# A change to a kernel

A Trainium2 kernel in Tile for eight cores. Each change is traced through the code before it is run; then its result is given, and at the end why.

## The inputs

From the reference program:

~~~python
kernel_name = 'mk_sandwich_d1_jaxref_r4_9dda8c'
~~~

The reference program's inputs, by name, type and shape, before any split over the cores:

~~~text
L0_attn_x: bfloat16 [1, 4096, 256]
L0_attn_ln1_g: bfloat16 [256]
L0_attn_ln1_b: bfloat16 [256]
L0_attn_ln2_g: bfloat16 [256]
L0_attn_ln2_b: bfloat16 [256]
L0_attn_att_mix_k: bfloat16 [1, 1, 256]
L0_attn_att_mix_v: bfloat16 [1, 1, 256]
L0_attn_att_mix_r: bfloat16 [1, 1, 256]
L0_attn_time_decay: bfloat16 [256]
L0_attn_time_first: bfloat16 [256]
L0_attn_Wk: bfloat16 [256, 256]
L0_attn_Wv: bfloat16 [256, 256]
L0_attn_Wr: bfloat16 [256, 256]
L0_attn_Wo: bfloat16 [256, 256]
L0_attn_ffn_mix_k: bfloat16 [1, 1, 256]
L0_attn_ffn_mix_r: bfloat16 [1, 1, 256]
L0_attn_Wk_ffn: bfloat16 [1024, 256]
L0_attn_Wr_ffn: bfloat16 [256, 256]
L0_attn_Wv_ffn: bfloat16 [256, 1024]
L0_ffn_w1s: bfloat16 [256, 1024]
L0_ffn_w2s: bfloat16 [256, 1024]
L0_ffn_w3s: bfloat16 [1024, 256]
L0_ffn_W1: bfloat16 [8, 256, 1024]
L0_ffn_W2: bfloat16 [8, 256, 1024]
L0_ffn_W3: bfloat16 [8, 1024, 256]
L0_ffn_Wg: bfloat16 [256, 8]
~~~

## The kernel

This version passes the check below. Parts that the changes do not touch are left out, as marked.

~~~python
import numpy as np
import ml_dtypes
import concourse.bass as bass
import concourse.tile as tile
from concourse import mybir
from concourse.libnrt import PhysicalAddress, get_dma_mask_from_physical, logical_to_physical_core_id
F32 = mybir.dt.float32
BF16 = mybir.dt.bfloat16
FP16 = mybir.dt.float16
AF = mybir.ActivationFunctionType
OP = mybir.AluOpType
AX = mybir.AxisListType
NCORES = 8
T = 512
C = 256
FF = 1024
NE = 8
CAP = 96
OVF = 640
BIG = 1.0e30
def input_shard_spec():
    return {}
def _tables():
# ... lines 24 to 33 left out
    cf[:, 513:545] = np.tile(np.arange(8, dtype=np.float32) + OVF, 4)[None]
    cf[:, 545:577] = np.tile(8.0 - np.arange(8, dtype=np.float32), 4)[None]
# ... lines 36 to 48 left out
def kernel(tc, ins, outs):
    nc = tc.nc
    ET = mybir.EngineType
    FB_ENG = (ET.Activation, ET.PE, ET.DVE, ET.SP, ET.Pool)
    SKIP = "a count of 512 tokens"
    nc.scalar.preload_act_table_set("natural_log_exp_and_others")
    I = {k.replace("L0_", "").replace("attn_", ""): v[tuple(slice(None) for _ in v.shape)] for k, v in ins.items()}
# ... lines 56 to 58 left out
    V, S, G, PE = nc.vector, nc.scalar, nc.gpsimd, nc.tensor
    SYNC = mybir.DependencyInfo(mybir.DependencyClass.Sync, mybir.DependencyReason.DATA)
    NOSYNC = mybir.DependencyInfo(mybir.DependencyClass.NoSync, mybir.DependencyReason.DATA)
# ... lines 62 to 69 left out
    with ExitStack() as es:
# ... lines 71 to 77 left out
        def t(shape, dt=F32, name=None, pool=cst, **k):
            return pool.tile(shape, dt, name=name, **k)
# ... lines 80 to 106 left out
        ch = t([128, T + 256], FP16, "ch")
        wg = t([128, 2, NE], BF16, "wg")
        iotaj = cf[:, 0:513]
        ectab, wt8, slotid, ovid = cf[:, 513:545], cf[:, 545:577], cf[:, 577:585], cf[:, 585:593]
# ... lines 111 to 114 left out
        def loadw(e, pool, after=None):
# ... lines 116 to 121 left out
            for d in (nc.sync.dma_start(out=a[:], in_=s1.rearrange("(h p) f -> p h f", p=128)),
                      nc.sync.dma_start(out=b[:], in_=s2.rearrange("(h p) f -> p h f", p=128)),
                      nc.sync.dma_start(out=c[:], in_=s3.rearrange("(h p) c -> p h c", p=128))):
                if after is not None:
                    tc.add_manual_dep(d.ins, after.ins.name, SYNC, reason="the exchange goes first")
            w1.append(a); w2.append(b); w3.append(c)
        x1 = t([128, 4, C], F32, "x1", p1)
        with es1, tc.manual_schedule(engines={ET.PE, ET.Activation, ET.DVE, ET.Pool}):
# ... lines 130 to 138 left out
            wps = ps1.tile([128, 512], F32, name="wps")
            def keep_warm(n, w=512):
                for _ in range(n):
                    PE.matmul(wps[:, 0:w], lhsT=warm[:, 0:128], rhs=warm[:, 0:w], start=True, stop=True, skip_group_check=True)
            def table(name):
                S.preload_act_table_set(name)
            def psum_tr(name):
                return ps1.tile([128, 512], BF16, name=name, tag="tr", bufs=3)
            MK, MV, GN1, BN1, MR, TD, TF, GN2, BN2, FK, FR = range(11)
            prm = t([128, 2, 16], F32, "prm")
            omx = t([128, 2, 16], F32, "omx")
            msk = t([128, 2, 4], F32, "msk")
            def P(n, h):
                return prm[:, h, n:n + 1]
            def params_t(src, n, p):
                for h in range(2):
                    PE.transpose(p[:, h * 16:h * 16 + n], src[:, h * 128:(h + 1) * 128], idb[0:n, 0:n])
                return p
            def params_e(p, n0, n):
                return V.tensor_copy(prm[:, :, n0:n0 + n], p[:, 0:32].rearrange("p (h n) -> p h n", h=2)[:, :, 0:n])
            def trans_w(n):
                p = psum_tr("wtp")
                for cc in range(2):
                    for dd in range(2):
                        PE.transpose(p[:, cc * 256 + dd * 128:cc * 256 + (dd + 1) * 128], raw[n][:, dd, cc * 128:(cc + 1) * 128], idb)
                return p
            def new_w(n):
                return t([128, 2, C], BF16, n, p1)
            WA = {n: new_w("A" + n) for n in ("Wk", "Wv", "Wr", "Wr_ffn")}
            WB = {n: new_w("B" + n) for n in ("Wk", "Wv", "Wr", "Wr_ffn")}
            TW = {n: new_w("T" + n) for n in ("Wk", "Wv", "Wr", "Wo", "Wr_ffn")}
            def flat(w):
                return w[:].rearrange("p a b -> p (a b)")
# ... lines 172 to 206 left out
            V.bn_aggr(mv[0:2, 4, :], st[0:2, 4, :])
            S.activation(lnv[:, 0:5], mv[:, :, 1], AF.Ln, bias=epsc[:, 1:2], scale=1.0 + 1e-5)
            S.activation(rs1[:], lnv[:, 0:5], AF.Exp, scale=-0.5)
            S.copy(flat(TW["Wk"]), pT["Wk"][:])
            V.scalar_tensor_tensor(nb1[:], mv[:, 0:4, 0], -1.0, rs1[:, 0:4], OP.mult, OP.mult)
            S.activation(xn[:, 3, :], xb[:, 3, :], AF.Identity, bias=nb1[:, 3:4], scale=rs1[:, 3:4])
            for i in range(3):
                V.tensor_scalar(xn[:, i, :], xb[:, i, :], mv[:, i, 0:1], rs1[:, i:i + 1], OP.subtract, OP.mult)
            first = params_e(ppA, 0, 7)
            G.tensor_scalar(xnh[:], xh[:], mv[0:2, 4, 0:1], rs1[0:2, 4:5], OP.subtract, OP.mult)
            def later(d):
                tc.add_manual_dep(d.ins, first.ins.name, SYNC, reason="small loads go first")
            for n in ["Wo", "Wr_ffn"]:
                raw[n] = t([128, 2, C], BF16, "raw" + n, raww)
                later(nc.sync.dma_start(out=raw[n][:], in_=I[n].rearrange("(h p) c -> p h c", p=128)))
            later(nc.sync.dma_start(out=wg[:], in_=I["ffn_Wg"].rearrange("(h p) e -> p h e", p=128)))
            raw["Wk_ffn"] = t([128, 8, C], BF16, "rawWkf", p1)
            later(nc.sync.dma_start(out=raw["Wk_ffn"][:], in_=I["Wk_ffn"].rearrange("(h p) c -> p h c", p=128)))
# ... lines 225 to 227 left out
            loadw(0, wts, first)
            S.copy(flat(TW["Wv"]), pT["Wv"][:])
            xps = []
            for h in range(2):
# ... lines 232 to 236 left out
            tl0 = ps1.tile([128, 4], F32, name="tl0", tag="tail")
# ... lines 238 to 240 left out
            keep_warm(1)
            G.tensor_scalar(msk[:, :, 0:2], prm[:, :, GN1:BN1 + 1], tab[:, 16:17], None, OP.mult)
            S.activation(xnT[:, 0, 2:514], xps[0][:], AF.Identity, bias=P(BN1, 0), scale=P(GN1, 0))
            for cc in range(2):
                V.tensor_scalar(WA["Wk"][:, cc, :], TW["Wk"][:, cc, :], P(MK, cc), None, OP.mult)
            V.tensor_scalar(xnT[:, 1, 2:514], xps[1][:], P(GN1, 1), P(BN1, 1), OP.mult, OP.add)
            S.activation(xnT[:, 0, 0:2], tl0[:, 0:2], AF.Identity, bias=msk[:, 0, 1:2], scale=msk[:, 0, 0:1])
            V.tensor_scalar(omx[:, :, 0:7], prm[:, :, 0:7], -1.0, 1.0, OP.mult, OP.add)
            for cc in range(2):
                V.tensor_scalar(WB["Wk"][:, cc, :], TW["Wk"][:, cc, :], omx[:, cc, MK:MK + 1], None, OP.mult)
            V.tensor_scalar(xnT[:, 1, 0:2], tl0[:, 2:4], msk[:, 1, 0:1], msk[:, 1, 1:2], OP.mult, OP.add)
            for cc in range(2):
                V.tensor_scalar(WA["Wv"][:, cc, :], TW["Wv"][:, cc, :], P(MV, cc), None, OP.mult)
# ... lines 254 to 258 left out
            V.tensor_scalar(wdec[:], ewp[:], -1.0, None, OP.mult)
            S.copy(flat(TW["Wr"]), p[:])
            for cc in range(2):
                S.activation(WB["Wv"][:, cc, :], TW["Wv"][:, cc, :], AF.Copy, scale=omx[:, cc, MV:MV + 1])
            S.activation(lnv[:, 5:10], mv[:, :, 1], AF.Ln, bias=epsc[:, 0:1])
            S.activation(rs0[:], lnv[:, 5:10], AF.Exp, scale=-0.5)
            for cc in range(2):
                G.tensor_tensor(WA["Wr"][:, cc, :], TW["Wr"][:, cc, :], P(MR, cc).to_broadcast([128, C]), OP.mult)
            G.tensor_tensor(flat(WB["Wr"]), flat(TW["Wr"]), flat(WA["Wr"]), OP.subtract)
            dgh = t([128, 2, 4, 128], BF16, "dgh", wk)
            for i in range(4):
                S.activation(dgh[:, 0, i, :], idb, AF.Identity, scale=rs0[:, i:i + 1])
            kS = t([128, 2, 513], F32, "kS", wk)
            vS = t([128, 2, 513], BF16, "vS", wk)
            rS = t([128, 2, 513], F32, "rS", wk)
            ppS = t([128, 2, 513], F32, "ppS", wk)
            wj = t([128, 2, 513], F32, "wj", wk)
            st6 = t([128, 6], F32, "st6", wk)
            def proj(n, h, between=None):
                p = ps1.tile([128, 512], F32, name="pj", tag="pj", bufs=3)
                k = 0
                for W, off in ((WA[n], 2), (WB[n], 1)):
                    if off == 1 and between is not None:
                        between()
                    for cc in range(2):
                        PE.matmul(p[:], lhsT=W[:, cc, h * 128:(h + 1) * 128], rhs=xnT[:, cc, off:off + 512], start=k == 0, stop=k == 3)
                        k += 1
                return p
            def proj_tail(p, n, col):
                for h in range(2):
                    k = 0
                    for W, off in ((WA[n], 1), (WB[n], 0)):
                        for cc in range(2):
                            PE.matmul(p[:, col + h:col + h + 1], lhsT=W[:, cc, h * 128:(h + 1) * 128], rhs=xnT[:, cc, off:off + 1], start=k == 0, stop=k == 3, skip_group_check=True)
                            k += 1
            def sub_zb(h):
                G.tensor_tensor(zb[h][:, 0:512], ppS[:, h, 0:512], ppS[:, h, 1:513], OP.subtract)
            def scan_pp(h):
                V.tensor_tensor_scan(ppS[:, h, 2:513], wdec[:, h:h + 1].to_broadcast([128, 511]), pk[h][:, 0:511], kS[:, h, 0:1], OP.add, OP.max)
                if h == 0:
                    sub_zb(0)
                V.tensor_tensor(za[h][:, 1:512], pk[h][:, 0:511], ppS[:, h, 2:513], OP.subtract)
            def vcopy(h):
                S.copy(vS[:, h, 1:513], pv[h][:])
                S.copy(vS[:, h, 0:1], tl2[:, h:h + 1])
            tl1 = ps1.tile([128, 2], F32, name="tl1", tag="tail")
            pk = [proj("Wk", 0, lambda: proj_tail(tl1, "Wk", 0))]
            pk.append(proj("Wk", 1))
            V.tensor_scalar(kS[:, :, 0], tl1[:], tab[:, 16:17], tab[:, 17:18], OP.mult, OP.add)
            V.tensor_copy(ppS[:, :, 0:2], kS[:, :, 0:1].to_broadcast([128, 2, 2]))
            pv = [proj("Wv", 0)]
            tl2 = ps1.tile([128, 4], F32, name="tl2", tag="tail")
            proj_tail(tl2, "Wv", 0)
            proj_tail(tl2, "Wr", 2)
            ppB = params_t(prB, 4, psum_tr("pp_ps"))
            scan_pp(0)
            scan_pp(1)
            S.activation(ek[0][:, 0:512], za[0][:, 0:512], AF.Exp)
            vcopy(0)
            G.tensor_tensor(ekv[0][:, 0:512], ek[0][:, 0:512], vS[:, 0, 0:512], OP.mult)
            sub_zb(1)
            S.activation(zb[0][:, 0:512], zb[0][:, 0:512], AF.Exp, bias=wdec[:, 0:1])
            S.copy(kS[:, 0, 1:513], pk[0][:])
            pv.append(proj("Wv", 1))
            S.activation(ek[1][:, 0:512], za[1][:, 0:512], AF.Exp)
            vcopy(1)
            S.copy(prm[:, :, GN2:GN2 + 4], ppB[:, 0:32].rearrange("p (h n) -> p h n", h=2)[:, :, 0:4])
            G.tensor_tensor(ekv[1][:, 0:512], ek[1][:, 0:512], vS[:, 1, 0:512], OP.mult)
            S.activation(zb[1][:, 0:512], zb[1][:, 0:512], AF.Exp, bias=wdec[:, 1:2])
            S.copy(kS[:, 1, 1:513], pk[1][:])
            G.tensor_copy(rs0b[:], rs0[:])
            G.tensor_tensor(rs0l[:], rs0[:], rs0b[:], OP.subtract)
            G.tensor_copy(rs0lb[:], rs0l[:])
            G.tensor_scalar(u20[:], prm[:, :, TF], -1.0, 20.0, OP.mult, OP.add)
            for h in range(2):
                G.tensor_tensor(d0[h][:], kS[:, h, :], ppS[:, h, :], OP.subtract)
            for h in range(2):
                V.tensor_tensor_scan(bbS[:, h, 1:513], zb[h][:, 0:512], ek[h][:, 0:512], 0.0, OP.mult, OP.add)
                V.tensor_tensor_scan(aaS[:, h, 1:513], zb[h][:, 0:512], ekv[h][:, 0:512], 0.0, OP.mult, OP.add)
                if h == 0:
                    V.tensor_copy(st6[:, 4:6], ppS[:, :, 512])
            V.tensor_copy(st6[:, 0:4].rearrange("p (s h) -> p s h", s=2), abS[:, :, :, 512])
            for i in range(4):
                V.tensor_scalar(dgh[:, 1, i, :], idb, rs0l[:, i:i + 1], None, OP.mult)
            pr = [proj("Wr", h) for h in range(2)]
            for h in range(2):
                S.activation(rS[:, h, 1:513], pr[h][:], AF.Relu, bias=epsc[:, 2:3])
                S.activation(rS[:, h, 0:1], tl2[:, 2 + h:3 + h], AF.Relu, bias=epsc[:, 2:3])
            for h in range(2):
                S.activation(rS[:, h, :], rS[:, h, :], AF.Exp, scale=-1.0, bias=epsc[:, 2:3])
            for h in range(2):
                S.activation(rS[:, h, :], rS[:, h, :], AF.Ln, bias=1.0)
            WkfT = t([128, 2, FF], BF16, "WkfT", p1)
            WvfT = t([128, 8, C], BF16, "WvfT", p1)
            def wkf(k):
                cc_, g = k // 2, k % 2
                p = psum_tr("wtp2")
                for f in range(4):
                    PE.transpose(p[:, f * 128:(f + 1) * 128], raw["Wk_ffn"][:, g * 4 + f, cc_ * 128:(cc_ + 1) * 128], idb)
                return p, WkfT[:, cc_, g * 512:(g + 1) * 512]
            def wvf(g):
                p = psum_tr("wtp3")
                for f in range(2):
                    for dd in range(2):
                        PE.transpose(p[:, f * 256 + dd * 128:f * 256 + (dd + 1) * 128], raw["Wv_ffn"][:, dd, (g * 2 + f) * 128:(g * 2 + f + 1) * 128], idb)
                return p, WvfT[:, g * 2:(g + 1) * 2, :].rearrange("p a b -> p (a b)")
            pWo = trans_w("Wo")
            pWrf = trans_w("Wr_ffn")
            pkf0 = wkf(0)
            keep_warm(4)
            stp = ps1.tile([6, 128], F32, name="stp", tag="tail")
            PE.transpose(stp[:], st6[:], idf[:])
            V.tensor_copy(mine[:], stp[:])
            aoP = [ps1.tile([128, 2, C], F32, name="ao", tag="pj", bufs=3) for _ in range(2)]
            aoH = ps1.tile([1, C], F32, name="aoh", tag="pj", bufs=3)
            def ao0(i):
                for part in range(2):
                    PE.matmul(aoP[i // 2][:, i % 2, :], lhsT=dgh[:, part, i, :], rhs=xb[:, i, :], start=part == 0 and i % 2 == 0, stop=False, skip_group_check=True)
            for i in range(4):
                ao0(i)
            for part, dd in enumerate((rs0b, rs0lb)):
                PE.matmul(aoH[:], lhsT=dd[0:1, 4:5], rhs=xh[0:1, :], start=part == 0, stop=False, skip_group_check=True)
            with tc.collective(replica_groups=groups, shared_outs=[every[:]], sems=1) as cc:
                (recv,) = cc.sems
                inc = cc.remote_dma_broadcast_einops(every[:], mine[:], remote_sem=recv, repeat="R p f -> S p R f")
                cc.wait_inc(recv, inc, acquire=[every[:]])
            for q in range(2):
                G.tensor_tensor(wco[:, q, :], tab[:, 0:8], wdec[:, q:q + 1].to_broadcast([128, 8]), OP.mult)
            for q in range(2):
                G.tensor_tensor(wco[:, q, :], wco[:, q, :], tab[:, 8:16], OP.add)
            G.tensor_scalar(omx[:, :, GN2:GN2 + 4], prm[:, :, GN2:GN2 + 4], -1.0, 1.0, OP.mult, OP.add)
            G.tensor_scalar(msk[:, :, 2:4], prm[:, :, GN2:BN2 + 1], tab[:, 16:17], None, OP.mult)
            for h in range(2):
                V.tensor_scalar(d0[h][:], d0[h][:], u20[:, h:h + 1], None, OP.min)
                S.activation(ek[h][:], d0[h][:], AF.Exp, bias=P(TF, h))
            for h in range(2):
                S.activation(sr[h][:], rS[:, h, :], AF.Exp, scale=-1.0)
            S.copy(flat(TW["Wo"]), pWo[:])
            for h in range(2):
                V.scalar_tensor_tensor(wj[:, h, :], iotaj, ewp[:, h:h + 1], ppS[:, h, :], OP.mult, OP.add)
            for h in range(2):
                G.tensor_tensor(den[h][:], ek[h][:], bbS[:, h, :], OP.add)
            keep_warm(2)
            evT = ps1.tile([128, 8, 6], F32, name="evT", tag="tail")
            for r in range(8):
                PE.transpose(evT[:, r, :], every[:, r, :], idf[0:6, 0:6])
            ev4 = evT[:].rearrange("p r (s h) -> p s h r", h=2)
            got = V.tensor_tensor(Et[:, :, 0:8], ev4[:, 2], wco[:], OP.add)
            for e in range(1, 7):
                loadw(e, wts, got)
            V.tensor_tensor(num[0][:], ek[0][:], vS[:, 0, :], OP.mult)
            Pm = t([128, 2], F32, "Pm", wk)
            V.tensor_reduce(Pm[:], Et[:], axis=AX.X, op=OP.max)
            V.tensor_tensor(num[1][:], ek[1][:], vS[:, 1, :], OP.mult)
            G.tensor_tensor(num[1][:], num[1][:], aaS[:, 1, :], OP.add)
            V.tensor_tensor(Et[:, :, 0:8], Et[:, :, 0:8], Pm[:].unsqueeze(2).to_broadcast([128, 2, 8]), OP.subtract)
            S.activation(Et[:, :, 0:8], Et[:, :, 0:8], AF.Exp)
            rw = t([128, 2, 513], BF16, "rw", p1)
            for h in range(2):
                V.tensor_scalar(wj[:, h, :], wj[:, h, :], Pm[:, h:h + 1], 22.0, OP.subtract, OP.min)
                S.activation(ek[h][:], wj[:, h, :], AF.Exp)
            GAB = t([128, 2, 2, 8], F32, "GAB", wk)
            for s in range(2):
                V.tensor_tensor(GAB[:, s], ev4[:, s], Et[:, :, 0:8], OP.mult)
            AB0 = t([128, 2, 2], F32, "AB0", wk)
            V.tensor_reduce(AB0[:], GAB[:], axis=AX.X, op=OP.add)
            pk1 = wkf(1)
            keep_warm(13)
            for h in range(2):
                V.tensor_tensor(den[h][:], den[h][:], ek[h][:], OP.mult)
                S.activation(za[h][:], den[h][:], AF.Ln, bias=AB0[:, 1, h:h + 1])
            V.tensor_tensor(num[0][:], num[0][:], aaS[:, 0, :], OP.add)
            for h in range(2):
                S.activation(den[h][:], za[h][:], AF.Exp, scale=-1.0)
                (G if h else V).tensor_tensor(num[h][:], num[h][:], ek[h][:], OP.mult)
            for h in range(2):
                V.scalar_tensor_tensor(num[h][:], num[h][:], AB0[:, 0, h:h + 1], sr[h][:], OP.add, OP.mult)
            for h in range(2):
                V.tensor_tensor(rw[:, h, :], num[h][:], den[h][:], OP.mult)
            S.copy(flat(TW["Wr_ffn"]), pWrf[:])
            S.copy(pkf0[1], pkf0[0][:])
            V.tensor_copy(pk1[1], pk1[0][:])
            for cc in range(2):
                G.tensor_tensor(WA["Wr_ffn"][:, cc, :], TW["Wr_ffn"][:, cc, :], P(FR, cc).to_broadcast([128, C]), OP.mult)
            G.tensor_tensor(flat(WB["Wr_ffn"]), flat(TW["Wr_ffn"]), flat(WA["Wr_ffn"]), OP.subtract)
            wgc = t([128, 2, NE], F32, "wgc")
            mv2 = t([128, 5, 2], F32, "mv2", p1)
            V.memset(mv2[:, 4, :], 1.0)
            rs2 = t([128, 5], F32, "rs2", p1)
            nb2 = t([128, 5], F32, "nb2", p1)
            ln2v = t([128, 5], F32, "ln2v", p1)
            xn2 = t([128, 4, C], BF16, "xn2", p1)
            xn2h = t([1, C], BF16, "xn2h", p1)
            def ao1(i, d):
                js = slice(0, 1) if i == 4 else slice(1 + i * 128, 1 + (i + 1) * 128)
                o = aoH[:] if i == 4 else aoP[i // 2][:, i % 2, :]
                PE.matmul(o, lhsT=rw[:, d, js], rhs=TW["Wo"][:, d, :], start=False, stop=d == 1, skip_group_check=True)
            def stats2(i):
                n = 1 if i == 4 else 128
                V.bn_stats(st2[0:n, i, :], aoH[:] if i == 4 else aoP[i // 2][:, i % 2, :])
            def aggr2(i):
                n = 1 if i == 4 else 128
                V.bn_aggr(mv2[0:n, i, :], st2[0:n, i, :])
            def std2(a, b):
                S.activation(ln2v[:, a:b], mv2[:, a:b, 1], AF.Ln, bias=epsc[:, 0:1])
                S.activation(rs2[:, a:b], ln2v[:, a:b], AF.Exp, scale=-0.5)
            for d in range(2):
                for i in range(4):
                    ao1(i, d)
            for d in range(2):
                ao1(4, d)
            wgs = ps1.tile([128, NE], F32, name="wgs", tag="tail")
            for h in range(2):
                PE.matmul(wgs[:], lhsT=oneb, rhs=wg[:, h, :], start=h == 0, stop=h == 1)
            pk2 = wkf(2)
            pv0 = wvf(0)
            pk3 = wkf(3)
            keep_warm(5)
            stats2(0)
            stats2(1)
            aggr2(0)
            aggr2(1)
            std2(0, 2)
            S.copy(pk2[1], pk2[0][:])
            stats2(2)
            stats2(3)
            stats2(4)
            aggr2(2)
            aggr2(3)
            aggr2(4)
            std2(2, 5)
            V.scalar_tensor_tensor(nb2[:, 0:2], mv2[:, 0:2, 0], -1.0, rs2[:, 0:2], OP.mult, OP.mult)
            V.tensor_scalar(pv0[1], pv0[0][:], 0.5, None, OP.mult)
            for h in range(2):
                V.scalar_tensor_tensor(wgc[:, h, :], wgs[:], -1.0 / C, wg[:, h, :], OP.mult, OP.add)
            V.scalar_tensor_tensor(nb2[:, 2:5], mv2[:, 2:5, 0], -1.0, rs2[:, 2:5], OP.mult, OP.mult)
            for i in range(2):
                S.activation(xn2[:, i, :], aoP[0][:, i, :], AF.Identity, bias=nb2[:, i:i + 1], scale=rs2[:, i:i + 1])
            V.tensor_scalar(xn2[:, 2, :], aoP[1][:, 0, :], mv2[:, 2, 0:1], rs2[:, 2:3], OP.subtract, OP.mult)
            V.tensor_copy(pk3[1], pk3[0][:])
            V.tensor_scalar(xn2[:, 3, :], aoP[1][:, 1, :], mv2[:, 3, 0:1], rs2[:, 3:4], OP.subtract, OP.mult)
            S.activation(xn2h[:], aoH[:], AF.Identity, bias=nb2[0:1, 4:5], scale=rs2[0:1, 4:5])
            table("gelu_and_others")
            pts = [ps1.tile([128, 512], BF16, name="x2p", tag="tr", bufs=3) for h in range(2)]
            pth = ps1.tile([128, 2, 2], BF16, name="x2h", tag="tail")
            def trans2(i):
                for h in (1, 0):
                    hs = slice(h * 128, (h + 1) * 128)
                    if i == 4:
                        PE.transpose(pth[:, h, 0:1], xn2h[:, hs], idb[0:1, 0:1])
                    else:
                        PE.transpose(pts[h][:, i * 128:(i + 1) * 128], xn2[:, i, hs], idb)
            trans2(0)
            trans2(1)
            pv1 = wvf(1)
            for i in (2, 3, 4):
                trans2(i)
            V.tensor_scalar(pv1[1], pv1[0][:], 0.5, None, OP.mult)
            esA.close()
            wk = es1.enter_context(tc.sbuf_pool(name="wk2", bufs=1))
            tmp = es1.enter_context(tc.sbuf_pool(name="tmp2", bufs=2))
            x2T = t([128, 2, 513], BF16, "x2T", wk)
            xB = t([128, 2, 512], BF16, "xB", wk)
            xk2 = t([128, 2, 512], BF16, "xk2", wk)
            V.tensor_scalar(x2T[:, 1, 1:513], pts[1][:], P(GN2, 1), P(BN2, 1), OP.mult, OP.add)
            V.tensor_scalar(x2T[:, 0, 1:513], pts[0][:], P(GN2, 0), P(BN2, 0), OP.mult, OP.add)
            for h in (1, 0):
                S.activation(x2T[:, h, 0:1], pth[:, h, 0:1], AF.Identity, bias=msk[:, h, 3:4], scale=msk[:, h, 2:3])
            V.tensor_scalar(xk2[:, 1, :], x2T[:, 1, 1:513], P(FK, 1), None, OP.mult)
            V.tensor_scalar(xk2[:, 0, :], x2T[:, 0, 1:513], P(FK, 0), None, OP.mult)
            V.tensor_scalar(xB[:, 1, :], x2T[:, 1, 0:512], omx[:, 1, FK:FK + 1], None, OP.mult)
            S.activation(xB[:, 0, :], x2T[:, 0, 0:512], AF.Copy, scale=omx[:, 0, FK:FK + 1])
            V.tensor_tensor(xk2[:, 1, :], xk2[:, 1, :], xB[:, 1, :], OP.add)
            V.tensor_tensor(xk2[:, 0, :], xk2[:, 0, :], xB[:, 0, :], OP.add)
            S.copy(x1[:, 0:2, :], aoP[0][:])
            S.copy(x1[:, 2:4, :], aoP[1][:])
            kfT = t([128, 8, 512], BF16, "kfT", wk)
            ths = []
            def rr(i):
                p = ps1.tile([128, C], F32, name="rr", tag="tr", bufs=3)
                k = 0
                for W, off in ((WA["Wr_ffn"], 1), (WB["Wr_ffn"], 0)):
                    for cc_ in (1, 0):
                        PE.matmul(p[:], lhsT=x2T[:, cc_, off + i * 128:off + (i + 1) * 128], rhs=W[:, cc_, :], start=k == 0, stop=k == 3)
                        k += 1
                th = t([128, C], F32, "th", tmp, bufs=4)
                S.activation(th[:], p[:], AF.Tanh, scale=0.5)
                ths.append(th)
            keep_warm(2)
            rr(0)
            rr(1)
            kfp = []
            def kf(f, cc_):
                if cc_ == 1:
                    kfp.append(ps1.tile([128, 512], F32, name="kf", tag="pj", bufs=3))
                PE.matmul(kfp[f][:], lhsT=WkfT[:, cc_, f * 128:(f + 1) * 128], rhs=xk2[:, cc_, :], start=cc_ == 1, stop=cc_ == 0)
            kf(0, 1)
            for f in range(8):
                if f < 7:
                    kf(f + 1, 1)
                kf(f, 0)
                rl = t([128, 512], BF16, "rl", tmp, bufs=3)
                if f in (0, 2):
                    V.tensor_scalar(rl[:], kfp[f][:], 0.0, None, OP.max)
                else:
                    S.activation(rl[:], kfp[f][:], AF.Relu)
                (G if f in (1, 3) else V).tensor_tensor(kfT[:, f, :], rl[:], rl[:], OP.mult)
                if f in (1, 3):
                    p, dst = wvf(2 + f // 2)
                    V.tensor_scalar(dst, p[:], 0.5, None, OP.mult)
            rr(2)
            rr(3)
            table("natural_log_exp_and_others")
            x2 = t([128, 4, C], F32, "x2", wk)
            st3 = t([128, 8, 6], F32, "st3", wk)
            mv3 = t([128, 8, 2], F32, "mv3", wk)
            rs3 = t([128, 8], F32, "rs3", wk)
            nb3 = t([128, 4], F32, "nb3", wk)
            ln3 = t([128, 8], F32, "ln3", wk)
            X = t([128, 4, C], F32, "X", act)
            hs0 = t([128, 2, 512], BF16, "hsh0", act)
            stt = t([128, 9], F32, "stt", act)
            G.memset(stt[:, 0:1], 0.0)
            hi = t([128, 4, C], BF16, "hi", act)
            hiT = t([128, 2, 512], BF16, "hiT", act)
            XT = t([128, 2, 512], F32, "XT", wk)
            kvp = []
            def kv(i):
                p = ps1.tile([128, C], F32, name="kvp", tag="pj", bufs=3)
                for f in range(8):
                    PE.matmul(p[:], lhsT=kfT[:, f, i * 128:(i + 1) * 128], rhs=WvfT[:, f, :], start=f == 0, stop=f == 7)
                kvp.append(p)
            neghalf = t([128, 1], F32, "neghalf", wk)
            G.memset(neghalf[:], -0.5)
            def th2(i):
                V.scalar_tensor_tensor(ths[i][:], ths[i][:], 1.0, kvp[i][:], OP.add, OP.mult)
            def sx2(i, eng):
                eng.tensor_tensor(x2[:, i, :], ths[i][:], x1[:, i, :], OP.add)
            def stats3(src, k):
                V.bn_stats(st3[:, k, :], src)
                V.bn_aggr(mv3[:, k, :], st3[:, k, :])
            def std3(k):
                if k < 4:
                    S.activation(ln3[:, k:k + 1], mv3[:, k, 1:2], AF.Ln, bias=epsc[:, 0:1])
                    S.activation(rs3[:, k:k + 1], ln3[:, k:k + 1], AF.Exp, scale=-0.5)
                    return
                G.tensor_scalar(ln3[:, k:k + 1], mv3[:, k, 1:2], 1e-5, None, OP.add)
                G.tensor_tensor(rs3[:, k:k + 1], ln3[:, k:k + 1], neghalf[:], OP.pow)
            def mkX(i):
                V.scalar_tensor_tensor(X[:, i, :], x2[:, i, :], rs3[:, i:i + 1], xb[:, i, :], OP.mult, OP.add)
            def trX(i):
                px = ps1.tile([128, 2, 128], F32, name="xtp", tag="tr", bufs=3)
                for h in range(2):
                    PE.transpose(px[:, h, :], X[:, i, h * 128:(h + 1) * 128], idf[:])
                return px
            def cpX(i, px):
                S.copy(XT[:, :, i * 128:(i + 1) * 128], px[:])
            def logit(i):
                for h in range(2):
                    PE.matmul(lg[:, i, :], lhsT=XT[:, h, i * 128:(i + 1) * 128], rhs=wgc[:, h, :], start=h == 0, stop=h == 1, skip_group_check=True)
            def nbias3(i):
                V.scalar_tensor_tensor(nb3[:, i:i + 1], mv3[:, 4 + i, 0:1], -1.0, rs3[:, 4 + i:5 + i], OP.mult, OP.mult)
            def mkhi(i):
                S.activation(hi[:, i, :], X[:, i, :], AF.Identity, bias=nb3[:, i:i + 1], scale=rs3[:, 4 + i:5 + i])
            def mkhiT(i, cp=S.copy):
                ph = ps1.tile([128, 2, 128], BF16, name="hlp", tag="tr", bufs=3)
                for h in range(2):
                    PE.transpose(ph[:, h, :], hi[:, i, h * 128:(h + 1) * 128], idb)
                cp(hiT[:, :, i * 128:(i + 1) * 128], ph[:])
            for i in range(4):
                kv(i)
            lg = ps1.tile([128, 4, NE], F32, name="lg", tag="tail")
            lgs = t([128, 4, NE], F32, "lgs", act)
            keep_warm(3)
            px = {}
            def half(f, z):
                for p, w in zip(h01[f], (w1[0], w2[0])):
                    for h in range(2):
                        PE.matmul(p[:, z * 256:(z + 1) * 256], lhsT=w[:, h, f * 128:(f + 1) * 128], rhs=hiT[:, h, z * 256:(z + 1) * 256],
                                  start=z == 0 and h == 0, stop=h == 1, skip_group_check=True)
            th2(0)
            sx2(0, G)
            th2(1)
            sx2(1, G)
            stats3(x2[:, 0, :], 0)
            std3(0)
            th2(2)
            sx2(2, G)
            stats3(x2[:, 1, :], 1)
            std3(1)
            mkX(0)
            px[0] = trX(0)
            keep_warm(4)
            th2(3)
            sx2(3, G)
            stats3(x2[:, 2, :], 2)
            cpX(0, px[0])
            std3(2)
            stats3(X[:, 0, :], 4)
            std3(4)
            mkX(1)
            px[1] = trX(1)
            keep_warm(2)
            cpX(1, px[1])
            stats3(x2[:, 3, :], 3)
            std3(3)
            logit(0)
            mkX(2)
            px[2] = trX(2)
            keep_warm(2)
            nbias3(0)
            mkhi(0)
            stats3(X[:, 1, :], 5)
            std3(5)
            cpX(2, px[2])
            mkhiT(0)
            logit(1)
            mkX(3)
            px[3] = trX(3)
            keep_warm(2)
            stats3(X[:, 2, :], 6)
            std3(6)
            nbias3(1)
            mkhi(1)
            cpX(3, px[3])
            stats3(X[:, 3, :], 7)
            std3(7)
            nbias3(2)
            mkhi(2)
            mkhiT(1)
            logit(2)
            h01 = [[ps1.tile([128, 512], F32, name="h0", tag="pj", bufs=3) for _ in range(2)]]
            h01.append([ps1.tile([128, 512], F32, name="h1", tag="pj", bufs=3), wps])
            mkhiT(2)
            half(0, 0)
            V.tensor_scalar(hi[:, 3, :], X[:, 3, :], mv3[:, 7, 0:1], rs3[:, 7:8], OP.subtract, OP.mult)
            mkhiT(3, V.tensor_copy)
            half(1, 0)
            logit(3)
            V.tensor_copy(lgs[:], lg[:])
            table("gelu_and_others")
            half(0, 1)
            half(1, 1)
            noff = t([128, 4], F32, "noff", act)
            G.tensor_tensor(noff[:], mv3[:, 0:4, 0], rs3[:, 0:4], OP.mult)
            g1s = [t([128, 512], BF16, "g1s%d" % _, act) for _ in range(2)]
            g2s = [t([128, 512], BF16, "g2s%d" % _, act) for _ in range(2)]
            for f in range(2):
                S.copy(g2s[f][:], h01[f][1][:])
            for f in range(2):
                S.activation(g1s[f][:], h01[f][0][:], AF.Gelu)
            for f in range(2):
                G.tensor_tensor(hs0[:, f, :], g1s[f][:], g2s[f][:], OP.mult)
        with ExitStack() as es2:
            ps2 = es2.enter_context(tc.psum_pool(name="ps2", bufs=1, reuse_waits="tile"))
            mo = es2.enter_context(tc.sbuf_pool(name="mo", bufs=1, reuse_waits="tile"))
            for e in range(7, 9):
                loadw(e, mo)
            mt = es2.enter_context(tc.sbuf_pool(name="mt", bufs=3))
            hs1 = t([128, 6, 512], BF16, "hsh", mo)
            def shared_h(f, late=False):
                p1 = ps2.tile([128, 512], F32, name="h1", tag="h", bufs=6)
                p2 = ps2.tile([128, 512], F32, name="h2", tag="h", bufs=6)
                for p, w in ((p1, w1[0]), (p2, w2[0])):
                    for h in range(2):
                        PE.matmul(p[:], lhsT=w[:, h, f * 128:(f + 1) * 128], rhs=hiT[:, h, :], start=h == 0, stop=h == 1)
                g1 = t([128, 512], BF16, "g1", mt)
                S.activation(g1[:], p1[:], AF.Gelu)
                if f < 4:
                    g2 = t([128, 512], BF16, "g2", mt)
                    S.copy(g2[:], p2[:])
                    G.tensor_tensor(hs1[:, f - 2, :], g1[:], g2[:], OP.mult)
                    return None
# ... lines 732 to 747 left out
            PT = t([128, 4, 512], BF16, "PT", mo)
            yg = t([128, 4, C], BF16, "yg", mo)
            def shared_y(i, f):
                return PE.matmul(yt[i][:], lhsT=(hs0[:, f] if f < 2 else hs1[:, f - 2])[:, i * 128:(i + 1) * 128], rhs=w3[0][:, f, :], start=f == 0, stop=False, skip_group_check=True)
            def hidden(e, g):
                p1 = ps2.tile([128, 4, CAP], F32, name="e1", tag="h", bufs=6)
                p2 = ps2.tile([128, 4, CAP], F32, name="e2", tag="h", bufs=6)
                for p, w in ((p1, w1[e + 1]), (p2, w2[e + 1])):
                    for f in range(4):
                        for h in range(2):
                            ff = (g * 4 + f) * 128
                            PE.matmul(p[:, f, :], lhsT=w[:, h, ff:ff + 128], rhs=xg[:, e, h, :], start=h == 0, stop=h == 1)
                g1 = t([128, 4, CAP], BF16, "g1e", mt)
                S.activation(g1[:], p1[:], AF.Gelu)
                V.tensor_tensor(he[e][:, g * 4:(g + 1) * 4, :], g1[:], p2[:], OP.mult)
            def down(e):
                p = ps2.tile([128, 2, CAP], F32, name="yep", tag="ms", bufs=2)
                for f in range(8):
                    for h in range(2):
                        PE.matmul(p[:, h, :], lhsT=w3[e + 1][:, f, h * 128:(h + 1) * 128], rhs=he[e][:, f, :], start=f == 0 and h == 0, stop=f == 7, skip_group_check=True)
                V.tensor_copy(yTs[:, :, bass.ds(first_[e], CAP)], p[:])
            with tc.manual_schedule(engines={ET.PE, ET.Activation, ET.DVE, ET.Pool}):
                cum = ps2.tile([128, 5, NE], F32, name="cum", tag="ms", bufs=2)
# ... lines 771 to 777 left out
                for i in range(4):
                    PE.matmul(cum[:, i + 1:5, :], lhsT=oneb, rhs=oh[:, i, :].unsqueeze(1).to_broadcast([128, 4 - i, NE]), start=False, stop=i == 3, skip_group_check=True)
                V.tensor_tensor_scan(stt[:, 1:9], oneb[:, 0:8], cum[:, 4, :], 0.0, OP.mult, OP.add)
                V.scalar_tensor_tensor(eqb[:], cum[:, 0:4, :], float(CAP), ectab.rearrange("p (i e) -> p i e", i=4), OP.is_ge, OP.mult)
                V.tensor_tensor(eq[:], cum[:, 0:4, :], stt[:, 0:8].unsqueeze(1).to_broadcast([128, 4, NE]), OP.add)
                V.tensor_tensor(eq[:], eq[:], eqb[:], OP.max)
                V.tensor_tensor(eq[:], eq[:], oh[:], OP.mult)
                V.tensor_reduce(slot[:], eq[:], axis=AX.X, op=OP.add)
                for i in range(4):
                    V.tensor_scalar(Pm_[:, i, :], iotaS, slot[:, i:i + 1], None, OP.is_equal)
# ... lines 788 to 793 left out
                for i in range(4):
                    G.tensor_scalar(X[:, i, :], X[:, i, :], noff[:, i:i + 1], None, OP.subtract)
                shared_h(4)
                for h in range(2):
                    p = ps2.tile([128, T], F32, name="gp", tag="h", bufs=6)
                    for i in range(4):
                        PE.matmul(p[:], lhsT=hi[:, i, h * 128:(h + 1) * 128], rhs=Pm_[:, i, :], start=i == 0, stop=i == 3)
                    if h == 0:
                        S.copy(xgs[:, h, 0:T], p[:])
                    else:
                        V.tensor_copy(xgs[:, h, 0:T], p[:])
# ... lines 805 to 810 left out
                for e in range(NE):
# ... lines 812 to 814 left out
                    if e == 0:
                        for i in range(4):
                            V.tensor_scalar(dg[:, i, :], idh, slot[:, i:i + 1], None, OP.mult)
                        srp = ps2.tile([128, 512], F32, name="srp", tag="ms", bufs=2)
                    elif e == 1:
                        PE.matmul(srp[:], lhsT=oneh, rhs=dg[:].rearrange("p i f -> p (i f)"), start=True, stop=True)
                        S.copy(srow[:], srp[:])
                    elif e == 2:
                        for k in range(4):
# ... lines 824 to 826 left out
                yt = [ps2.tile([128, C], F32, name="y", tag="h", bufs=6) for i in range(4)]
# ... lines 828 to 832 left out
                for z in range(2):
                    p = ps2.tile([128, 2, C], BF16, name="ytp", tag="ms", bufs=2)
                    for k in range(2):
                        ks = slice((2 * z + k) * 128, (2 * z + k + 1) * 128)
                        for h in range(2):
                            PE.transpose(p[:, k, h * 128:(h + 1) * 128], yTs[:, h, ks], idb)
                    (V.tensor_copy if z else S.copy)(yg[:, 2 * z:2 * z + 2, :], p[:])
                for i in (1, 2, 3):
                    shared_y(i, 0)
            def dense_overflow(ev):
# ... lines 843 to 847 left out
                for f in range(8):
                    p1 = ps2.tile([128, 512], F32, name="o1", tag="h", bufs=6)
                    p2 = ps2.tile([128, 512], F32, name="o2", tag="h", bufs=6)
# ... lines 851 to 873 left out
            with tc.manual_schedule(engines={ET.PE, ET.Activation, ET.DVE}):
                def stats5(i):
                    for k in range(4):
                        PE.matmul(yt[i][:], lhsT=PT[:, k, i * 128:(i + 1) * 128], rhs=yg[:, k, :], start=False, stop=k == 3, skip_group_check=True)
                    V.bn_stats(st5[:, i, :], yt[i][:])
                    V.bn_aggr(mv5[:, i, :], st5[:, i, :])
                    S.activation(ln5[:, i:i + 1], mv5[:, i, 1:2], AF.Ln, bias=epsc[:, 0:1])
                    S.activation(rs5[:, i:i + 1], ln5[:, i:i + 1], AF.Exp, scale=-0.5)
                def norm5(i):
                    V.scalar_tensor_tensor(nb5[:, i:i + 1], mv5[:, i, 0:1], -1.0, rs5[:, i:i + 1], OP.mult, OP.mult)
                    S.activation(yn[:, i, :], yt[i][:], AF.Identity, bias=nb5[:, i:i + 1], scale=rs5[:, i:i + 1])
                def fin5(i):
                    V.tensor_tensor(fin[:, i, :], yn[:, i, :], X[:, i, :], OP.add)
                for f in range(1, 3):
                    sy = shared_y(1, f)
                    if f == 1:
                        pl = S.preload_act_table_set("natural_log_exp_and_others")
                        tc.add_manual_dep(pl.ins, sy.ins.name, NOSYNC, reason="after the branch")
# ... lines 892 to 898 left out
                for i in (2, 3):
# ... lines 900 to 903 left out
                    if i == 2:
                        norm5(2)
                V.tensor_scalar(yn[:, 3, :], yt[3][:], mv5[:, 3, 0:1], rs5[:, 3:4], OP.subtract, OP.mult)
                fin5(3)
            def own(i):
                nc.sync.dma_start(out=orr[:, 0, i, :], in_=fin[:, i, :])
# ... lines 910 to 935 left out
~~~

## The check

Each version is built for the chip and then run in the instruction-level simulator with its race detector on. The run must end, and the outputs must be finite and agree with the reference within bounds. A version can fail by a data race, a semaphore race, a deadlock, NaN or inf, wrong values, a read of memory that it has not written, or a refusal by the build. The simulator fills memory that was never written with NaN and refuses most reads of bytes that still belong to an earlier tile. Tile gives a tile its slot at its first write; tiles of one tag take their slots in the order in which the code first writes them, while other ready work may be reordered; a deadlock over slots is found when the kernel is built. The race detector takes semaphore waits and drains, with what follows from them, as order. Queue order serves between TensorE's matmuls and transposes, except in the row-tile case below; on another engine it does not order a compute instruction's write after an earlier compute instruction's read, whatever the distance. It also counts as data races, when nothing orders them, two engines on one PSUM bank and 32-partition quadrant, reads included; two matmuls from different row tiles of one tiling mode into one bank and quadrant; and two Pool instructions in which different Q7 cores both read or both write the same 16 partitions, the cores being counted from each operand's start partition. A wait on an engine's compute instruction covers its earlier compute instructions. Most reads of SBUF or PSUM bytes last written under another tensor's name are refused, padding included.

## Change 1, to the kernel above

~~~diff
--- before.py
+++ after.py
@@ -462,6 +462,8 @@
             def std2(a, b):
                 S.activation(ln2v[:, a:b], mv2[:, a:b, 1], AF.Ln, bias=epsc[:, 0:1])
                 S.activation(rs2[:, a:b], ln2v[:, a:b], AF.Exp, scale=-0.5)
+            pk2 = wkf(2)
+            S.copy(pk2[1], pk2[0][:])
             for d in range(2):
                 for i in range(4):
                     ao1(i, d)
@@ -470,34 +472,32 @@
             wgs = ps1.tile([128, NE], F32, name="wgs", tag="tail")
             for h in range(2):
                 PE.matmul(wgs[:], lhsT=oneb, rhs=wg[:, h, :], start=h == 0, stop=h == 1)
-            pk2 = wkf(2)
             pv0 = wvf(0)
             pk3 = wkf(3)
+            S.activation(pv0[1], pv0[0][:], AF.Copy, scale=0.5)
             keep_warm(5)
             stats2(0)
             stats2(1)
             aggr2(0)
             aggr2(1)
             std2(0, 2)
-            S.copy(pk2[1], pk2[0][:])
             stats2(2)
             stats2(3)
+            V.scalar_tensor_tensor(nb2[:, 0:1], mv2[:, 0:1, 0], -1.0, rs2[:, 0:1], OP.mult, OP.mult)
             stats2(4)
             aggr2(2)
             aggr2(3)
             aggr2(4)
+            S.activation(xn2[:, 0, :], aoP[0][:, 0, :], AF.Identity, bias=nb2[:, 0:1], scale=rs2[:, 0:1])
             std2(2, 5)
-            V.scalar_tensor_tensor(nb2[:, 0:2], mv2[:, 0:2, 0], -1.0, rs2[:, 0:2], OP.mult, OP.mult)
-            V.tensor_scalar(pv0[1], pv0[0][:], 0.5, None, OP.mult)
+            V.tensor_scalar(xn2[:, 1, :], aoP[0][:, 1, :], mv2[:, 1, 0:1], rs2[:, 1:2], OP.subtract, OP.mult)
             for h in range(2):
                 V.scalar_tensor_tensor(wgc[:, h, :], wgs[:], -1.0 / C, wg[:, h, :], OP.mult, OP.add)
             V.scalar_tensor_tensor(nb2[:, 2:5], mv2[:, 2:5, 0], -1.0, rs2[:, 2:5], OP.mult, OP.mult)
-            for i in range(2):
-                S.activation(xn2[:, i, :], aoP[0][:, i, :], AF.Identity, bias=nb2[:, i:i + 1], scale=rs2[:, i:i + 1])
             V.tensor_scalar(xn2[:, 2, :], aoP[1][:, 0, :], mv2[:, 2, 0:1], rs2[:, 2:3], OP.subtract, OP.mult)
+            S.activation(xn2[:, 3, :], aoP[1][:, 1, :], AF.Identity, bias=nb2[:, 3:4], scale=rs2[:, 3:4])
+            S.activation(xn2h[:], aoH[:], AF.Identity, bias=nb2[0:1, 4:5], scale=rs2[0:1, 4:5])
             V.tensor_copy(pk3[1], pk3[0][:])
-            V.tensor_scalar(xn2[:, 3, :], aoP[1][:, 1, :], mv2[:, 3, 0:1], rs2[:, 3:4], OP.subtract, OP.mult)
-            S.activation(xn2h[:], aoH[:], AF.Identity, bias=nb2[0:1, 4:5], scale=rs2[0:1, 4:5])
             table("gelu_and_others")
             pts = [ps1.tile([128, 512], BF16, name="x2p", tag="tr", bufs=3) for h in range(2)]
             pth = ps1.tile([128, 2, 2], BF16, name="x2h", tag="tail")
@@ -508,12 +508,9 @@
                         PE.transpose(pth[:, h, 0:1], xn2h[:, hs], idb[0:1, 0:1])
                     else:
                         PE.transpose(pts[h][:, i * 128:(i + 1) * 128], xn2[:, i, hs], idb)
-            trans2(0)
-            trans2(1)
+            for i in range(5):
+                trans2(i)
             pv1 = wvf(1)
-            for i in (2, 3, 4):
-                trans2(i)
-            V.tensor_scalar(pv1[1], pv1[0][:], 0.5, None, OP.mult)
             esA.close()
             wk = es1.enter_context(tc.sbuf_pool(name="wk2", bufs=1))
             tmp = es1.enter_context(tc.sbuf_pool(name="tmp2", bufs=2))
@@ -523,13 +520,14 @@
             V.tensor_scalar(x2T[:, 1, 1:513], pts[1][:], P(GN2, 1), P(BN2, 1), OP.mult, OP.add)
             V.tensor_scalar(x2T[:, 0, 1:513], pts[0][:], P(GN2, 0), P(BN2, 0), OP.mult, OP.add)
             for h in (1, 0):
-                S.activation(x2T[:, h, 0:1], pth[:, h, 0:1], AF.Identity, bias=msk[:, h, 3:4], scale=msk[:, h, 2:3])
+                V.tensor_scalar(x2T[:, h, 0:1], pth[:, h, 0:1], msk[:, h, 2:3], msk[:, h, 3:4], OP.mult, OP.add)
             V.tensor_scalar(xk2[:, 1, :], x2T[:, 1, 1:513], P(FK, 1), None, OP.mult)
             V.tensor_scalar(xk2[:, 0, :], x2T[:, 0, 1:513], P(FK, 0), None, OP.mult)
             V.tensor_scalar(xB[:, 1, :], x2T[:, 1, 0:512], omx[:, 1, FK:FK + 1], None, OP.mult)
             S.activation(xB[:, 0, :], x2T[:, 0, 0:512], AF.Copy, scale=omx[:, 0, FK:FK + 1])
             V.tensor_tensor(xk2[:, 1, :], xk2[:, 1, :], xB[:, 1, :], OP.add)
             V.tensor_tensor(xk2[:, 0, :], xk2[:, 0, :], xB[:, 0, :], OP.add)
+            V.tensor_scalar(pv1[1], pv1[0][:], 0.5, None, OP.mult)
             S.copy(x1[:, 0:2, :], aoP[0][:])
             S.copy(x1[:, 2:4, :], aoP[1][:])
             kfT = t([128, 8, 512], BF16, "kfT", wk)
~~~

### Trace

1. The hunks in order.
   - Hunk 1: `pk2 = wkf(2)` and its `S.copy` move ahead of the `ao1` loops (tag "tr", `WkfT[:, 1, 0:512]`).
   - Hunk 2a: the `pv0` evacuation moves from DVE to ScalarE, as `AF.Copy, scale=0.5`, and earlier.
   - Hunk 2b: `nb2[:, 0:2]` becomes `nb2[:, 0:1]`, placed before `stats2(4)`.
   - Hunk 2c: `xn2[:, 0]` stays on ScalarE, before `std2(2, 5)`. `xn2[:, 1]` goes to DVE and `xn2[:, 3]` to ScalarE; `xn2h` goes before the `pk3` copy.
   - Hunk 3: all five `trans2` calls precede `pv1 = wvf(1)`, and the `pv1` evacuation leaves this place.
   - Hunk 4: the two `x2T[:, h, 0:1]` writes go to DVE, and the `pv1` evacuation follows the `xk2` adds.

2. Do the three "tr" slots still turn without a cycle? With PE, ScalarE, DVE and Pool on a manual schedule, each engine runs in code order.
   - At this point `pWo`, `pWrf` and `pkf0` hold slots 0, 1 and 2. `pk1` takes slot 0 after `S.copy(flat(TW["Wo"]), pWo[:])`.
   - `pk2` takes slot 1, which needs `S.copy(flat(TW["Wr_ffn"]), pWrf[:])`. That stands before the new `pk2` lines on ScalarE. It follows the `den` and `za` activations, which rest on DVE, Pool and PE work written earlier, none of it on `ao1`.
   - So PE stalls at `pk2` until that copy and then goes on. `ao1` needed `rw`, whose inputs come from the same ScalarE stretch, so no new loop arises.

3. The middle of the rotation: `pv0` takes slot 2, freed by `S.copy(pkf0[1], pkf0[0][:])`. `pk3` takes slot 0, freed by `V.tensor_copy(pk1[1], pk1[0][:])`. Both are written before the hunk.
   - The order of first writes is still pk2, pv0, pk3.
   - ScalarE's new `S.activation(pv0[1], ...)` waits for PE to pass `ao1`, `wgs` and `wvf(0)`. `ao1` needs `rw` and `TW["Wo"]`, both produced by earlier code. `wgs` needs the "tail" slot from `evT`, whose last reader is the `GAB` product, also earlier. The activation can therefore start, and `std2(0, 2)` comes after it.

4. The end of the rotation: `trans2(0)` writes `pts[1]` and then `pts[0]`. They take the slots of `pk2` and `pv0`, both evacuated on ScalarE before any `xn2` write.
   - `pv1` takes slot 0 after `V.tensor_copy(pk3[1], pk3[0][:])`. Before that copy DVE needs only `xn2[:, 2]` and earlier work. PE reaches `pv1` after `trans2(3)` and `trans2(4)`, which need `xn2[:, 3]` and `xn2h` from ScalarE. Neither of those reads anything of `pv1`.
   - `rr(0)` and `rr(1)` take the `pts` slots after the two big `x2T` reads on DVE. The next "tr" tile is `wvf(2)` at f=1, needing the slot of `pv1`. Its reader `V.tensor_scalar(pv1[1], ...)` now follows the `xk2` adds, and `kf(0, ...)` needs those adds anyway.
   - Does that DVE instruction wait for something behind `wvf(2)`? It and the DVE work ahead of it need no PE work past `wvf(1)`, so there is no cycle.

5. Is there a wait cycle between ScalarE and DVE in the stats stretch?
   - DVE order: stats 0, 1, aggr 0, 1, stats 2, 3, `nb2[:, 0:1]`, stats 4, aggr 2, 3, 4, `xn2[:, 1]`, `wgc`, `nb2[:, 2:5]`, `xn2[:, 2]`, `pk3`.
   - ScalarE order: `pv0`, `std2(0, 2)`, `xn2[:, 0]`, `std2(2, 5)`, `xn2[:, 3]`, `xn2h`, table.
   - `std2(0, 2)` needs aggr 0 and 1. `nb2[:, 0:1]` needs `std2(0, 2)`. `xn2[:, 0]` needs that `nb2`. `std2(2, 5)` needs aggr 4. `nb2[:, 2:5]` needs `std2(2, 5)`, and `xn2[:, 3]` needs `nb2[:, 3:4]`.
   - Every arrow points forward in code order, so the stretch drains.

6. Is any `nb2` column now read unwritten? Column 1 is no longer written. Its former reader now uses `mv2[:, 1, 0:1], rs2[:, 1:2]` with subtract then multiply. Remaining reads are columns 0, 3 and 4. Column 0 comes from the new one-column write, 3 and 4 from `nb2[:, 2:5]`. For `xn2h`, row 0 of `mv2[:, 4, :]` comes from `aggr2(4)`, and the `memset` covers the other rows. Nothing reads a hole.

7. PSUM bank conflicts: `aoP[0]` is 2 × 256 fp32, exactly one 2 KiB bank.
   - ScalarE reads its half 0 for `xn2[:, 0]` while DVE soon reads half 1 for `xn2[:, 1]`. Likewise `aoP[1]` is read by DVE for `xn2[:, 2]` and by ScalarE for `xn2[:, 3]`.
   - The Trainium skill's PSUM page says ScalarE and VectorE reads of one bank and quadrant collide even on disjoint columns, so an order is needed.
   - Tile's bank tracker serializes same-bank pairs of two engines within one tensor, and each pair here is within one tile. `xn2[:, 1]` therefore waits for `xn2[:, 0]`, and `xn2[:, 3]` for `xn2[:, 2]`.
   - Do these extra waits close a loop with step 5? `xn2[:, 0]` needs `nb2[:, 0:1]`, earlier on DVE than `xn2[:, 1]`. `xn2[:, 2]` needs only `rs2` from `std2(2, 5)`, earlier on ScalarE than `xn2[:, 3]`. Both run forward.

8. Operand legality.
   - `S.activation(pv0[1], pv0[0][:], AF.Copy, scale=0.5)` reads bf16 PSUM and writes bf16 SBUF, which ScalarE may do. Halving is kept, so `WvfT[:, 0:2]` has the same values.
   - The new DVE `x2T[:, h, 0:1]` reads a bf16 PSUM column with two fp32 `[128, 1]` scalars of one dtype, `msk[:, h, 2:3]` and `msk[:, h, 3:4]`. Multiply then add equals the former scale and bias.
   - `msk[:, :, 2:4]` was written by Pool much earlier. All operands start at partition 0.

9. The `pth` bytes: PE writes columns 0 of each pair in `trans2(4)`, and the single-column bf16 transposes zero the neighbour, inside the tile. `pth` reuses the "tail" bank of `wgs`, whose last read is the `wgc` loop on DVE, before the DVE read of `pth`. PE's `trans2(4)` can wait on it.
   - Afterwards `xB[:, 1]` on DVE and `xB[:, 0]` on ScalarE read column 0 of `x2T`. Same-engine order alone would not make the DVE read safe for the race detector, which takes semaphore waits and drains, with what follows from them, as order. Tile records the dependency and emits the wait.

10. Does the late `pv1` evacuation cross `esA.close()` into freed memory? `WvfT` lives in `p1` and `pv1` in `ps1`; both are used after the close by `x1`, `kv` and `rr`. The transposes reading `raw["Wv_ffn"]` remain before the close, and the later `wvf` calls read that tile after it. `kv` reads `WvfT` far later and is ordered after the write.

11. Activation tables: `Ln` and `Exp` of `std2` stay before `table("gelu_and_others")`. The moved functions are `Copy` and `Identity`, which the skill calls filler present in every set. The `x2T` column leaves ScalarE altogether, so no load is needed there.

12. Weighing. The left-out lines (pool declarations, `st2`, `raw["Wv_ffn"]`) are not altered by the diff. The riskiest new access is ScalarE and DVE sharing the banks of `aoP[0]` and `aoP[1]` in `xn2`. It is closed by the same-tile bank order between `S.activation(xn2[:, 0, :], ...)` and `V.tensor_scalar(xn2[:, 1, :], ...)`, and its counterpart on `aoP[1]`. Next is the "tr" rotation, closed by the `pk3` copy standing before `pv1`. The forecast is that the version passes.

Verdict before the run: it passes the check (chance of passing: 90 in 100).

### Result

The version passed the check.

## Why change 1 passed

A near version deadlocked:

~~~text
concourse.bass_interp.DeadlockException: Deadlock detected!
Tile x2h_673 (needed by I-682, InstMatmult from kernel.py::506) is waiting for a slot of tag 'tail' of pool 'ps1' (bufs=1); all of that tag's slots are held by wgs_629.
If the tiles on a line above must be live at the same time, raise bufs= for their tag or give some of them another tag.
Core 0, ins I-683, InstMatmult from kernel.py::506 deadlocked waiting for instruction I-682, InstMatmult from kernel.py::506 to start in instruction I-683
Core 0, ins I-685, InstMatmult from kernel.py::363 deadlocked waiting for instruction I-683, InstMatmult from kernel.py::506 to start in instruction I-685
[cut]
~~~

From that version to this one:

~~~diff
--- before.py
+++ after.py
@@ -492,4 +492,6 @@
             std2(2, 5)
             V.tensor_scalar(xn2[:, 1, :], aoP[0][:, 1, :], mv2[:, 1, 0:1], rs2[:, 1:2], OP.subtract, OP.mult)
+            for h in range(2):
+                V.scalar_tensor_tensor(wgc[:, h, :], wgs[:], -1.0 / C, wg[:, h, :], OP.mult, OP.add)
             V.scalar_tensor_tensor(nb2[:, 2:5], mv2[:, 2:5, 0], -1.0, rs2[:, 2:5], OP.mult, OP.mult)
             V.tensor_scalar(xn2[:, 2, :], aoP[1][:, 0, :], mv2[:, 2, 0:1], rs2[:, 2:3], OP.subtract, OP.mult)
@@ -527,6 +529,4 @@
             V.tensor_tensor(xk2[:, 0, :], xk2[:, 0, :], xB[:, 0, :], OP.add)
             V.tensor_scalar(pv1[1], pv1[0][:], 0.5, None, OP.mult)
-            for h in range(2):
-                V.scalar_tensor_tensor(wgc[:, h, :], wgs[:], -1.0 / C, wg[:, h, :], OP.mult, OP.add)
             S.copy(x1[:, 0:2, :], aoP[0][:])
             S.copy(x1[:, 2:4, :], aoP[1][:])
~~~

The place where this version could most easily have broken is the single "tail" slot of `ps1`. `wgs` holds it until its last reader, the `wgc` loop on DVE, has run; `pth` (named "x2h") needs it at its first write, the `i == 4` transpose in `trans2`.

Here `V.scalar_tensor_tensor(wgc[:, h, :], wgs[:], -1.0 / C, ...)` stands before `nb2[:, 2:5]` and needs only `wgs` and `wg`. No DVE instruction written before the loop needs a `trans2` transpose or any PE work after it, so the slot comes free without anything from later PE work.

In the near version the same loop stood after the `xk2` adds and the `pv1` evacuation. Those DVE instructions need `x2T`, hence all transposes into `pts` and `pth`, and `pv1 = wvf(1)`, which PE issues after `trans2(4)`. DVE runs in code order under the manual schedule, so the read of `wgs` waited on PE while PE waited for the slot. The message says so: "Tile x2h_673 ... waiting for a slot of tag 'tail' ... held by wgs_629". The moved loop is the only difference.

The code gives `tag="tail"`, and the message gives `bufs=1` and the holder. That the slot comes free after the last reader is borne out by the two runs, which differ only in the place of that reader.

On a chip. No chip run of this version is shown, and a pass in the simulator leaves that open.

The trace in hindsight. The forecast was right. Step 9 decided it: it named `pth` reusing the bank of `wgs` and the `wgc` loop as the last reader, although step 12 ranked the shared `aoP` banks and the "tr" rotation as riskier.

The remark in step 9 that the single-column bf16 transposes zero the neighbour is true and harmless, since column 1 of `pth` is never read. 

Step 7 rests on Tile's same-bank ordering within one tensor; the pass settles it for the checker. Steps 2 to 4 on the "tr" slots are borne out by the build. Step 10 leans on pool declarations that are left out.

To carry over. When work is reordered under a manual schedule, check for each one-slot PSUM tag that the last reader of the old tile stands, on its own engine, before any instruction that needs PE work issued at or after the new tile's first write.
